# A change to a kernel

A Trainium2 kernel in Tile. Each change is traced through the code before it is run; then its result is given, and at the end why.

## The inputs

The reference program's inputs, by name, type and shape:

~~~text
L0_attn_x: float32 [4, 512, 128]
L0_attn_w_qkv: float32 [384, 128]
L0_attn_b_qkv: float32 [384]
L0_attn_w_out: float32 [128, 128]
L0_attn_b_out: float32 [128]
L0_ffn_Wg: float32 [128, 8]
L0_ffn_W1: float32 [8, 128, 256]
L0_ffn_b1: float32 [8, 256]
L0_ffn_W2: float32 [8, 256, 128]
L0_ffn_b2: float32 [8, 128]
L0_c: float32 [4, 128]
L0_wmod: float32 [128, 768]
L1_attn_Wq: float32 [128, 128]
L1_attn_Wk: float32 [128, 128]
L1_attn_Wv: float32 [128, 128]
L1_attn_Wo: float32 [128, 128]
L1_attn_bo: float32 [128]
L1_attn_betas: float32 [1, 4, 1, 1]
L1_attn_mem: float32 [4, 32, 32]
L1_attn_z: float32 [4, 32, 1]
L1_ffn_Wqkv: float32 [6, 128, 3072]
L1_ffn_q_scale: float32 [6, 64]
L1_ffn_k_scale: float32 [6, 64]
L1_ffn_Wo: float32 [6, 1024, 128]
L1_ffn_ln_g: float32 [6, 128]
L1_ffn_ln_b: float32 [6, 128]
L1_ffn_W1: float32 [6, 128, 682]
L1_ffn_b1: float32 [6, 682]
L1_ffn_W2: float32 [6, 341, 128]
L1_ffn_b2: float32 [6, 128]
L1_c: float32 [4, 128]
L1_wmod: float32 [128, 768]
~~~

## The kernel

This version passes the check below.

~~~python
from contextlib import ExitStack
import numpy as np
import concourse.bass as bass
import concourse.tile as tile
from concourse import mybir
from concourse._compat import with_exitstack
F32 = mybir.dt.float32
BF16 = mybir.dt.bfloat16
AF = mybir.ActivationFunctionType
ALU = mybir.AluOpType
AX = mybir.AxisListType
PSUM = bass.MemoryType.PSUM
B, S, D = 4, 512, 128
P = 128
NT = B * S
TB = S // P
H0, HD0 = 16, 8
KA = HD0 + 2
E, FH = 8, 256
H1, HD1 = 4, 32
DEPTH, HW, HDW, WIN = 6, 16, 64, 32
INNER = HW * HDW
NG = HW // 4
DI = int(D * 4 * 2 / 3)
FCH = [(c * P, min(P, DI - c * P)) for c in range((DI + P - 1) // P)]
HALF = HDW // 2
NWIN = S // WIN
UW = NWIN // 2
GK = 2 * WIN
EPS = 1e-5
NEG = -1e30
@with_exitstack
def adaln_kernel(ctx: ExitStack, tc: tile.TileContext, a: dict):
    nc = tc.nc
    mm = nc.tensor.matmul
    tr = nc.tensor.transpose
    act = nc.scalar.activation
    vec, pool_e = nc.vector, nc.gpsimd
    const = ctx.enter_context(tc.tile_pool(name="const", bufs=1))
    state = ctx.enter_context(tc.tile_pool(name="state", bufs=1))
    def load(src, shape, name, pool=const, q=None, **kw):
        t = pool.tile(list(shape), F32, name=name, **kw)
        (q or nc.sync).dma_start(t, src)
        return t
    xT = [state.tile([P, S], F32, name=f"xT{b}") for b in range(B)]
    zT = [state.tile([P, S], F32, name=f"zT{b}") for b in range(B)]
    wls = [ctx.enter_context(tc.tile_pool(name="wl0", bufs=1))]
    early = ctx.enter_context(ExitStack())
    ln = early.enter_context(tc.tile_pool(name="ln", bufs=4))
    wa = early.enter_context(tc.tile_pool(name="wa", bufs=1))
    moe = early.enter_context(tc.tile_pool(name="moe", bufs=2))
    def load_x(b):
        nc.sync.dma_start(xT[b], a["xT"][:, b * S : (b + 1) * S])
    load_x(0)
    def load_condition(n):
        return load(a[f"c{n}T"], [P, B], f"cT{n}", wa), load(a[f"wmod{n}"], [P, 6 * D], f"wmod{n}", moe, tag="h1")
    conds = [load_condition(0)]
    ident = load(a["ident"], [P, P], "ident")
    bo0 = load(a["bo0"], [P, 1], "bo0", wa)
    wqk = load(a["wqk0"], [P, 2, 4, P], "wqk0", wa)
    sb = load(a["sb0"], [P, 2, 5], "sb0", wa)
    cmask_f = load(a["cmask"], [P, P], "cmask_f", wa)
    wv = load(a["wv0"], [P, D], "wv0", wa)
    bv = wa.tile([P, D], F32, name="bv0")
    nc.sync.dma_start(bv, a["bv0"].broadcast_to([P, D]))
    load_x(1)
    mean_w = const.tile([P, P], F32, name="mean_w")
    pool_e.memset(mean_w, 1.0 / D)
    ones_w = const.tile([P, P], F32, name="ones_w")
    pool_e.memset(ones_w, 1.0)
    mhalf = const.tile([P, TB], F32, name="mhalf")
    pool_e.memset(mhalf, -0.5)
    ident_b = const.tile([P, P], BF16, name="ident_b")
    pool_e.tensor_copy(ident_b, ident)
    cmask_b = const.tile([P, P], BF16, name="cmask_b")
    pool_e.tensor_copy(cmask_b, cmask_f)
    wmask_b = const.tile([P, 2, UW, GK], BF16, name="wmask_b")
    zb = wa.tile([P, D], F32, name="zb")
    pool_e.memset(zb, 0.0)
    mz = wa.tile([P, D], F32, name="mz")
    pool_e.memset(mz, 0.0)
    g1 = wa.tile([P, 1], F32, name="g1")
    g1c = wa.tile([P, 1], F32, name="g1c")
    def load_layer(l):
        wl = wls[l % 2]
        wqkv = load(a["Wqkv"][l], [P, 3 * INNER], "wqkv2", wl)
        wo = load(a["Wo"][l].rearrange("(h p) d -> p h d", p=P), [P, 2 * NG, D], "wo2", wl)
        w1 = load(a["W1"][l], [P, 2 * DI], "w12", wl)
        w2 = wl.tile([P, len(FCH), D], F32, name="w22")
        for c, (r0, m) in enumerate(FCH):
            nc.sync.dma_start(w2[0:m, c, :], a["W2"][l, r0 : r0 + m, :])
        prm = load(a["prm"][l], [P, 13], "prm", wl)
        return wqkv, wo, w1, w2, prm
    layers = {}
    wo0 = wa.tile([P, D], F32, name="wo0")
    wg = wa.tile([P, E], F32, name="wg")
    low = wa.tile([P, E, E], F32, name="low")
    ew1 = wa.tile([P, E, FH], F32, name="ew1")
    ew2 = wa.tile([P, E, 2, D], F32, name="ew2")
    eb1 = wa.tile([P, E, 2], F32, name="eb1")
    eb2 = wa.tile([E, D], F32, name="eb2")
    wqkv1 = wa.tile([P, 3, D], F32, name="wqkv1")
    wo1 = wa.tile([P, D], F32, name="wo1")
    bo1 = wa.tile([P, 1], F32, name="bo1")
    gb = wa.tile([P, 1], F32, name="gb1")
    zin = wa.tile([P, 1], F32, name="zin")
    def load_second():
        load_x(2)
        for t, n in ((wo0, "wo0"), (wg, "wg"), (eb1, "eb1"), (eb2, "eb2")):
            nc.sync.dma_start(t, a[n])
        nc.sync.dma_start(low, a["low"].broadcast_to([P, E, E]))
        for t, n in ((ew1, "ew1"), (ew2, "ew2")):
            nc.sync.dma_start(t, a[n])
        load_x(3)
    def load_third():
        conds.append(load_condition(1))
        for t, n in ((bo1, "bo1"), (wqkv1, "wqkv1"), (wo1, "wo1")):
            nc.sync.dma_start(t, a[n])
        for h in range(H1):
            r = slice(h * HD1, (h + 1) * HD1)
            nc.sync.dma_start(mz[r, r], a["mem"][h])
            nc.sync.dma_start(zin[r, :], a["z"][h])
            nc.sync.dma_start(gb[r, :], a["betas"][:, h : h + 1].broadcast_to([HD1, 1]))
        wmask_f = load(a["wmask"], [P, 2, UW, GK], "wmask_f", moe, tag="h1")
        layers[0] = load_layer(0)
        return wmask_f
    def layernorm(src, ps, scale, bias, out):
        pm = ps.tile([P, S], F32, name="ln_ps", tag="small")
        mm(pm, mean_w, src, start=True, stop=True)
        xc = ln.tile([P, S], F32, name="ln_xc")
        vec.tensor_tensor(xc, src, pm, ALU.subtract)
        sq = ln.tile([P, S], F32, name="ln_sq")
        act(sq, xc, AF.Square)
        yield
        pv = ps.tile([P, S], F32, name="ln_ps", tag="small")
        for t in range(TB):
            mm(pv[:, t : t + 1], sq[:, t * P : (t + 1) * P], mean_w[:, 0:1], start=True, stop=True)
        rs = ln.tile([P, TB], F32, name="ln_rs")
        vec.tensor_scalar(rs, pv[:, 0:TB], EPS, None, ALU.add)
        pool_e.tensor_tensor(rs, rs, mhalf, ALU.pow)
        yield
        vec.tensor_tensor(
            sq.rearrange("p (t q) -> p t q", t=TB),
            ident.unsqueeze(1).broadcast_to([P, TB, P]),
            rs.unsqueeze(2).broadcast_to([P, TB, P]),
            ALU.mult,
        )
        yield False
        pb = ps.tile([P, S], F32, name="ln_ps", tag="small")
        mm(pb, ones_w, sq, start=True, stop=True)
        vec.tensor_tensor(xc, xc, pb, ALU.mult)
        pool_e.tensor_scalar(out, xc, scale, bias, ALU.mult, ALU.add)
        yield
    def run(pieces):
        for _ in pieces:
            pass
    def modulation(layer, ps):
        cT, wm = conds[layer]
        e = const.tile([P, B], F32, name=f"mod_e{layer}")
        act(e, cT, AF.Exp, scale=-1.0)
        vec.tensor_scalar(e, e, 1.0, None, ALU.add)
        vec.reciprocal(e, e)
        sl = const.tile([P, B], F32, name=f"mod_s{layer}")
        vec.tensor_tensor(sl, cT, e, ALU.mult)
        pm = ps.tile([P, S], F32, name="mod_ps", tag="small")
        for i in range(6):
            mm(pm[:, i * B : (i + 1) * B], wm[:, i * D : (i + 1) * D], sl, start=True, stop=True)
        mod = const.tile([P, 6, B], F32, name=f"mod{layer}")
        vec.tensor_copy(mod.rearrange("p s b -> p (s b)"), pm[:, 0 : 6 * B])
        yield
        for i in (1, 4):
            vec.tensor_scalar(mod[:, i, :], mod[:, i, :], 1.0, None, ALU.add)
        for i in (2, 5):
            g = mod[:, i, :]
            sg = const.tile([P, B], F32, name=f"mod_sg{layer}{i}")
            vec.tensor_scalar(sg, g, 0.0, 2.0, ALU.is_ge, ALU.mult)
            vec.tensor_scalar(sg, sg, -1.0, None, ALU.add)
            ab = const.tile([P, B], F32, name=f"mod_ab{layer}{i}")
            vec.scalar_tensor_tensor(ab, g, -1.0, g, ALU.mult, ALU.max)
            vec.tensor_scalar(ab, ab, 0.25, None, ALU.max)
            vec.tensor_tensor(g, sg, ab, ALU.mult)
        yield False
        return mod
    mods, gbos = {}, {}
    def col(layer, i, b):
        return mods[layer][:, i, b : b + 1]
    front = early.enter_context(ExitStack())
    front.enter_context(tc.manual_schedule())
    ps = front.enter_context(tc.tile_pool(name="ps0", bufs=1, space=PSUM))
    work = early.enter_context(tc.tile_pool(name="work0", bufs=2))
    io = early.enter_context(tc.tile_pool(name="io0", bufs=2))
    ps_s = front.enter_context(tc.tile_pool(name="ps0s", bufs=3, space=PSUM))
    ps_o = front.enter_context(tc.tile_pool(name="ps0o", bufs=1, space=PSUM))
    chain, rush, dense, norms = [], [], [], []
    def slot(*queues):
        for q in queues:
            for g in q[:1] if q is dense else sorted(q, key=lambda g: g is last[0]):
                try:
                    used = next(g) is not False
                except StopIteration:
                    q.remove(g)
                    continue
                if used:
                    last[0] = g
                    return True
        return False
    last = [None]
    done = set()
    def mark(name, pieces):
        yield from pieces
        done.add(name)
    def until(*names):
        while not done.issuperset(names):
            assert chain or rush or dense
            slot(rush, chain, dense)
            admit()
    rows = [slice(32 * g, 32 * g + 32) for g in range(4)]
    def attend(n, masks, left, right, last):
        ss = [ps_s.tile([P, 2, S], F32, name="s", tag="s") for _ in range(2)]
        for u in range(2):
            for x in range(2):
                mm(ss[u][:, x, masks[2]], masks[0], masks[1], start=True, stop=False, skip_group_check=True)
        for u in range(2):
            for x in range(2):
                g = rows[2 * u + x]
                mm(ss[u][:, x, :n], left(g), right(g), start=False, stop=last, skip_group_check=True)
        return ss
    def flow(b):
        yield from merge(b)
        yield from layernorm(xT[b], ps, col(0, 4, b), col(0, 3, b), zT[b])
        pl = ps.tile([P, S], F32, name="pl", tag="small")
        for t in range(TB):
            mm(pl[:, t * E : (t + 1) * E], zT[b][:, t * P : (t + 1) * P], wg, start=True, stop=True)
        pl3 = pl[:, 0 : TB * E].rearrange("p (t e) -> p t e", t=TB)
        nm = work.tile([P, TB], F32, name="r_nm")
        vec.reduce_max(nm, pl3, axis=AX.X, negate=True)
        ex = moe.tile([P, TB, E], F32, name="r_ex")
        vec.tensor_tensor(ex, pl3, nm.unsqueeze(2).broadcast_to([P, TB, E]), ALU.add)
        act(ex, ex, AF.Exp)
        yield
        cmp = work.tile([P, TB, E, E], F32, name="r_cmp", bufs=1)
        eq = work.tile([P, TB, E, E], F32, name="r_eq", bufs=1)
        yield False
        for t in range(TB):
            other = ex[:, t, :].unsqueeze(1).broadcast_to([P, E, E])
            own = ex[:, t, :].unsqueeze(2).broadcast_to([P, E, E])
            vec.tensor_tensor(cmp[:, t], other, own, ALU.is_gt)
            vec.tensor_tensor(eq[:, t], other, own, ALU.is_equal)
            pool_e.tensor_tensor(eq[:, t], eq[:, t], low, ALU.mult)
        yield False
        cf = cmp.rearrange("p t e f -> p (t e f)")
        vec.tensor_tensor(cf, cf, eq.rearrange("p t e f -> p (t e f)"), ALU.add)
        rank = work.tile([P, TB * E], F32, name="r_rank")
        vec.reduce_sum(rank, cmp.rearrange("p t e f -> p (t e) f"), axis=AX.X)
        exf = ex.rearrange("p t e -> p (t e)")
        vec.scalar_tensor_tensor(exf, rank, 1.5, exf, ALU.is_lt, ALU.mult)
        sm = work.tile([P, TB], F32, name="r_sm")
        vec.reduce_sum(sm, ex, axis=AX.X)
        vec.reciprocal(sm, sm)
        vec.tensor_tensor(ex, ex, sm.unsqueeze(2).broadcast_to([P, TB, E]), ALU.mult)
        yield False
        pt = ps.tile([P, S], F32, name="r_pt", tag="small")
        for t in range(TB):
            tr(pt[0:E, t * P : (t + 1) * P], ex[:, t, :], ident)
        sT = moe.tile([E, S], F32, name="sT")
        nc.scalar.copy(sT, pt[0:E, :])
        yield
        dense.append(experts(b, ex, sT))
    def experts(b, ex, sT):
        acc = moe.tile([P, TB, D], F32, name="acc")
        hid = {}
        def first(e):
            h1 = hid[e] = moe.tile([P, 2, S], F32, name="h1")
            p1 = ps_s.tile([P, 2, S], F32, name="p1", tag="s")
            for c in range(2):
                mm(p1[:, c, :], ew1[:, e, c * P : (c + 1) * P], zT[b], start=True, stop=True)
            for c in range(2):
                act(h1[:, c, :], p1[:, c, :], AF.Relu, bias=eb1[:, e, c : c + 1])
            yield
        py = ps.tile([P, TB, D], F32, name="yb", tag="small")
        for t in range(TB):
            mm(py[:, t, :], sT[:, t * P : (t + 1) * P], eb2, start=True, stop=True)
        vec.tensor_copy(acc, py)
        yield
        yield from first(0)
        for e in range(E):
            if e + 1 < E:
                yield from first(e + 1)
            h1 = hid.pop(e)
            py = ps.tile([P, TB, D], F32, name="ye", tag="small")
            for t in range(TB):
                for c in range(2):
                    mm(py[:, t, :], h1[:, c, t * P : (t + 1) * P], ew2[:, e, c, :], start=(c == 0), stop=(c == 1))
            for t in range(TB):
                vec.scalar_tensor_tensor(
                    acc[:, t, :], py[:, t, :], ex[:, t, e : e + 1], acc[:, t, :], ALU.mult, ALU.add
                )
            yield
        pt = ps.tile([P, S], F32, name="yt", tag="small")
        for t in range(TB):
            tr(pt[:, t * P : (t + 1) * P], acc[:, t, :], ident)
        vec.scalar_tensor_tensor(xT[b], pt, col(0, 5, b), xT[b], ALU.mult, ALU.add)
        yield
        norms.append(b)
    def norm1(b):
        yield from layernorm(xT[b], ps, col(1, 1, b), col(1, 0, b), zT[b])
        pool_e.tensor_scalar(xT[b], xT[b], gbos[1][:, b : b + 1], None, ALU.add)
    def modulate(layer, bo):
        mods[layer] = yield from modulation(layer, ps)
        g = gbos[layer] = const.tile([P, B], F32, name=f"gbo{layer}")
        vec.tensor_scalar(g, mods[layer][:, 2, :], bo, None, ALU.mult)
    def gates():
        act(g1, gb, AF.Exp, scale=-1.0)
        yield False
        vec.tensor_scalar(g1, g1, 1.0, None, ALU.add)
        vec.reciprocal(g1, g1)
        vec.tensor_scalar(g1c, g1, -1.0, 1.0, ALU.mult, ALU.add)
        for r in rows:
            vec.tensor_copy(zb[r, r], zin[r, :].broadcast_to([HD1, HD1]))
        yield False
    run(modulate(0, bo0))
    sbq = wa.tile([P, 4], F32, name="sbq")
    vec.tensor_scalar(sbq, sb[:, 0, 1:5], sb[:, 0, 0:1], None, ALU.mult)
    proj, peak, sums, mems, pend = {}, {}, {}, {}, []
    def exponentials(ss, n):
        pp = []
        for u in range(2):
            p = io.tile([P, 2, S], F32, name="p0", bufs=4)
            act(p[:, :, :n], ss[u][:, :, :n], AF.Exp)
            pp.append(p)
        return pp
    def turned(t):
        pt = ps.tile([P, S], F32, name="nt0", tag="small")
        tr(pt[0 : 4 * TB, 0:P], t.rearrange("p g t -> p (g t)"), ident)
        nt = work.tile([4 * TB, P], F32, name="ntS")
        vec.tensor_copy(nt, pt[0 : 4 * TB, 0:P])
        return nt
    class First:
        delay = 1
        def __init__(self, b, j):
            self.b, self.j = b, j
        def start(self):
            b, j = self.b, self.j
            if (b, j) == (0, 0):
                run(norm_in(0))
                chain.append(project(0))
                load_second()
            if j == 0 and b + 1 < B:
                chain.append(mark(("norm", b + 1), norm_in(b + 1)))
            if (b, j) == (0, 3):
                masks.append(load_third())
            if (b, j) == (1, 1):
                chain.extend([modulate(1, bo1), gates()])
            if j == 2 and b + 1 < B:
                until(("norm", b + 1))
                chain.insert(0, project(b + 1))
            until(("project", b, j))
            return True
        def maxima(self, qb):
            j, qk = self.j, proj[self.b][0]
            if qb == 0:
                self.peak = work.tile([P, 4, TB], F32, name="nm0", bufs=3)
            kl = (qb + 1) * P
            ss = attend(
                kl,
                (ident_b, cmask_b, slice(qb * P, kl)),
                lambda g: qk[g, 0, j, qb * P : kl],
                lambda g: qk[g, 1, j, :kl],
                True,
            )
            for u in range(2):
                vec.reduce_max(self.peak[:, 2 * u : 2 * u + 2, qb], ss[u][:, :, :kl], axis=AX.X, negate=True)
        def settle(self):
            pass
        def shift(self):
            nt = turned(self.peak)
            for g in range(4):
                r = 32 * g + KA
                nc.sync.dma_start(
                    proj[self.b][0][r : r + 1, 0, self.j, :].rearrange("p (t q) -> p t q", t=TB),
                    nt[g * TB : (g + 1) * TB, :],
                )
        def weights(self, kb):
            until(("values", self.b))
            j, qk = self.j, proj[self.b][0]
            k0 = kb * P
            ss = attend(
                S - k0,
                (cmask_b, ident_b, slice(0, P)),
                lambda g: qk[g, 1, j, k0 : k0 + P],
                lambda g: qk[g, 0, j, k0:],
                True,
            )
            return exponentials(ss, S - k0)
        def values(self, kb, pp):
            b, j = self.b, self.j
            if kb == 0:
                self.o = ps_o.tile([P, S], F32, name="o0", tag="o")
            k0 = kb * P
            for g in range(4):
                h0 = (4 * g + j) * (HD0 + 1)
                mm(
                    self.o[rows[g], k0:],
                    proj[b][1][:, kb, h0 : h0 + 32],
                    pp[g // 2][:, g % 2, : S - k0],
                    start=(kb == 0),
                    stop=(kb == TB - 1),
                    skip_group_check=True,
                )
            if kb == TB - 1:
                if b and j == 1:
                    until(("merge", b - 1))
                oS = work.tile([P, S], F32, name="oS0", bufs=5)
                nc.scalar.copy(oS, self.o)
                sums[b, j] = oS
                if j == 3:
                    done.add(("free", b))
                    (rush if b == B - 1 else chain).insert(0, flow(b))
    def norm_in(b):
        yield from layernorm(xT[b], ps, col(0, 1, b), col(0, 0, b), zT[b])
        pool_e.tensor_scalar(xT[b], xT[b], gbos[0][:, b : b + 1], None, ALU.add)
    def project(b):
        hT = zT[b]
        qk = io.tile([P, 2, 4, S], F32, name="qk0", bufs=3)
        v = io.tile([P, TB, H0 + 3, HD0 + 1], F32, name="v0")
        proj[b] = qk, v.rearrange("p t h d -> p t (h d)")
        for j in range(4):
            pp = ps_s.tile([P, 2, S], F32, name="pp", tag="s")
            for w in range(2):
                mm(pp[:, w, :], wqk[:, w, j, :], hT, start=True, stop=True)
            if j % 2 == 0:
                vec.tensor_scalar(
                    qk[:, 0, j, :], pp[:, 0, :], sb[:, 0, 1 + j : 2 + j], sb[:, 0, 0:1], ALU.add, ALU.mult
                )
                vec.tensor_scalar(qk[:, 1, j, :], pp[:, 1, :], sb[:, 1, 1 + j : 2 + j], None, ALU.add)
            else:
                act(qk[:, 0, j, :], pp[:, 0, :], AF.Identity, bias=sbq[:, j : j + 1], scale=sb[:, 0, 0:1])
                act(qk[:, 1, j, :], pp[:, 1, :], AF.Identity, bias=sb[:, 1, 1 + j : 2 + j])
            if j in (0, 3):
                js = slice(0, 1) if j == 0 else slice(1, 4)
                for w, row in ((0, HD0 + 1), (1, HD0)):
                    nc.sync.dma_start(qk[row::32, w, js, :], a["pos0"][w, :, js, :])
            if j in (0, 3):
                done.update(("project", b, x) for x in range(j + 1))
            yield
        pv = ps.tile([P, S], F32, name="pv0", tag="small")
        for t in range(TB):
            mm(pv[:, t * P : (t + 1) * P], hT[:, t * P : (t + 1) * P], wv, start=True, stop=True)
        pool_e.memset(v[:, :, H0:, :], 0.0)
        pool_e.memset(v[:, :, 0:H0, HD0 : HD0 + 1], 1.0)
        for t in range(TB):
            vec.tensor_tensor(
                v[:, t, 0:H0, 0:HD0],
                pv[:, t * P : (t + 1) * P].rearrange("p (h d) -> p h d", h=H0),
                bv.rearrange("p (h d) -> p h d", h=H0),
                ALU.add,
            )
        done.add(("values", b))
        yield
    def merge(b):
        os_ = [sums.pop((b, j)) for j in range(4)]
        oT = work.tile([P, S], F32, name="oT0", bufs=1)
        on = work.tile([P, TB, 4, 4, HD0], F32, name="on0", bufs=1)
        for y in range(0, TB, 2):
            pt = ps_s.tile([P, 2, 4, P], F32, name="ot0", tag="s")
            for t in range(2):
                for j in range(4):
                    tr(pt[:, t, j, :], os_[j][:, (y + t) * P : (y + t + 1) * P], ident)
            rr = work.tile([P, 2, 4, 4, 1], F32, name="rr0")
            for t in range(2):
                pg = pt[:, t].rearrange("p j (g e) -> p g j e", g=4)
                vec.reciprocal(rr[:, t], pg[:, :, :, HD0 : HD0 + 1])
                vec.tensor_tensor(on[:, y + t], pg[:, :, :, 0:HD0], rr[:, t].broadcast_to([P, 4, 4, HD0]), ALU.mult)
            yield
        done.add(("merge", b))
        to = ps.tile([P, S], F32, name="to0", tag="small")
        for t in range(TB):
            tr(to[:, t * P : (t + 1) * P], on[:, t].rearrange("p g j d -> p (g j d)"), ident)
        nc.scalar.copy(oT, to)
        yield
        py = ps.tile([P, S], F32, name="py0", tag="small")
        mm(py, wo0, oT, start=True, stop=True)
        vec.scalar_tensor_tensor(xT[b], py, col(0, 2, b), xT[b], ALU.mult, ALU.add)
        yield
    class Second:
        delay = 2
        def __init__(self, b):
            self.b = b
        def start(self):
            return ("project1", self.b) in done
        def maxima(self, qb):
            t = proj[1, self.b]
            if qb == 0:
                self.peak = work.tile([P, 4, TB], F32, name="nm0", bufs=3)
                self.sums = work.tile([P, 4, TB], F32, name="ls1")
            kl = (qb + 1) * P
            ss = attend(
                kl,
                (ident_b, cmask_b, slice(qb * P, kl)),
                lambda g: t[g, 0, qb * P : kl],
                lambda g: t[g, 1, :kl],
                True,
            )
            for u in range(2):
                vec.reduce_max(self.peak[:, 2 * u : 2 * u + 2, qb], ss[u][:, :, :kl], axis=AX.X, negate=True)
                for g in (2 * u, 2 * u + 1):
                    act(
                        t[:, 6, :kl],
                        ss[u][:, g % 2, :kl],
                        AF.Exp,
                        bias=self.peak[:, g, qb : qb + 1],
                        accum_out=self.sums[:, g, qb : qb + 1],
                    )
        def settle(self):
            act(self.sums, self.sums, AF.Ln)
            vec.tensor_tensor(self.peak, self.peak, self.sums, ALU.subtract)
        def shift(self):
            nt = turned(self.peak)
            for g in range(4):
                nc.sync.dma_start(
                    proj[1, self.b][32 * g : 32 * g + 1, 5, :].rearrange("p (t q) -> p t q", t=TB),
                    nt[g * TB : (g + 1) * TB, :],
                )
        def weights(self, kb):
            t = proj[1, self.b]
            k0 = kb * P
            n = S - k0
            ss = attend(
                n,
                (cmask_b, ident_b, slice(0, P)),
                lambda g: t[g, 1, k0 : k0 + P],
                lambda g: t[g, 0, k0:],
                False,
            )
            for g in range(4):
                r = slice(32 * g, 32 * g + 1)
                mm(ss[g // 2][:, g % 2, :n], ones_w[r, :], t[r, 5, k0:], start=False, stop=True, skip_group_check=True)
            return exponentials(ss, n)
        def values(self, kb, pp):
            b, t = self.b, proj[1, self.b]
            if kb == 0:
                self.o = ps_o.tile([P, S], F32, name="o1", tag="o")
            k0 = kb * P
            for g in range(4):
                mm(
                    self.o[rows[g], k0:],
                    t[:, 2, kb * P + 32 * g : kb * P + 32 * g + 32],
                    pp[g // 2][:, g % 2, : S - k0],
                    start=(kb == 0),
                    stop=(kb == TB - 1),
                    skip_group_check=True,
                )
            if kb == TB - 1:
                until(("memory", b))
                vec.scalar_tensor_tensor(t[:, 4, :], self.o, g1c, t[:, 4, :], ALU.mult, ALU.add)
                done.add(("free", B + b))
                chain.insert(0, output(b))
    def project1(b):
        t = proj[1, b] = io.tile([P, 8, S], F32, name="qk1", tag="qk0", bufs=3)
        pp = ps_s.tile([P, 2, S], F32, name="pp1", tag="s")
        for w in range(2):
            mm(pp[:, w, :], wqkv1[:, w, :], zT[b], start=True, stop=True)
        nc.scalar.copy(t[:, 0:2, :], pp)
        yield
        pv = ps.tile([P, S], F32, name="pv1", tag="small")
        for x in range(TB):
            ts = slice(x * P, (x + 1) * P)
            mm(pv[:, ts], zT[b][:, ts], wqkv1[:, 2, :], start=True, stop=True)
        vec.tensor_copy(t[:, 2, :], pv)
        pool_e.tensor_scalar(t[:, 3, :], t[:, 0, :], 0.0, None, ALU.min)
        done.add(("project1", b))
        chain.append(mark(("memory", b), memory(b)))
        yield
    def memory(b):
        t = proj[1, b]
        sq, om, rd = t[:, 3, :], t[:, 4, :], t[:, 7, :]
        act(sq, sq, AF.Exp)
        vec.scalar_tensor_tensor(sq, t[:, 0, :], 0.0, sq, ALU.max, ALU.add)
        yield False
        pd = ps.tile([P, S], F32, name="pd1", tag="small")
        mm(pd, zb, sq, start=True, stop=True)
        vec.tensor_scalar(rd, pd, 1e-6, None, ALU.add)
        yield
        for x in range(TB):
            ts = slice(x * P, (x + 1) * P)
            vec.reciprocal(rd[:, ts], rd[:, ts])
            yield False
        pm = ps.tile([P, S], F32, name="pm1", tag="small")
        mm(pm, mz, sq, start=True, stop=True)
        vec.scalar_tensor_tensor(om, pm, g1, rd, ALU.mult, ALU.mult)
        yield
    def output(b):
        py = ps.tile([P, S], F32, name="py1", tag="small")
        mm(py, wo1, proj[1, b][:, 4, :], start=True, stop=True)
        vec.scalar_tensor_tensor(xT[b], py, col(1, 2, b), xT[b], ALU.mult, ALU.add)
        yield
        yield from layernorm(xT[b], ps, col(1, 4, b), col(1, 3, b), zT[b])
    masks, waiting = [], list(range(B))
    def admit():
        if norms:
            b = norms.pop(0)
            (rush if b == B - 1 else chain).insert(0, mark(("norm1", b), norm1(b)))
        if waiting and done >= {("norm1", waiting[0]), ("free", waiting[0] + 1)}:
            (rush if waiting[0] == B - 1 else chain).insert(0, project1(waiting.pop(0)))
    units = [First(b, j) for b in range(B) for j in range(4)] + [Second(b) for b in range(B)]
    steps = [(u, s) for u in units for s in range(TB)]
    todo, late, ripe, turn_at, now = list(steps), [], [], {}, 0
    while todo or late or ripe or pend:
        admit()
        if todo and (todo[0][1] or todo[0][0].start()):
            u, s = todo.pop(0)
            u.maxima(s)
            if s == TB - 1:
                late.append((now + u.delay, u))
        tail = not isinstance(u, First)
        slot(*((chain, dense, rush) if tail else (dense, chain, rush)))
        if pend:
            x, kb, pp = pend.pop(0)
            x.values(kb, pp)
        if late and late[0][0] == now:
            x = late.pop(0)[1]
            x.shift()
            ripe += [(now + 2, x, kb) for kb in range(TB)]
        else:
            if late and late[0][0] == now + 1:
                late[0][1].settle()
            if tail or len(chain) > 1:
                slot(rush, *([dense, chain] if tail else [chain]))
        if ripe and ripe[0][0] <= now:
            _, x, kb = ripe.pop(0)
            pend.append((x, kb, x.weights(kb)))
        slot(*((rush, chain, dense) if tail or len(dense) < 2 else (rush, dense, chain)))
        if now == 24:
            pool_e.tensor_copy(wmask_b, masks.pop())
        now += 1
    while chain or rush or dense or norms:
        slot(rush, chain, dense)
        admit()
    early.close()
    with ExitStack() as ph:
        wls.append(ph.enter_context(tc.tile_pool(name="wl1", bufs=1)))
        cst = ph.enter_context(tc.tile_pool(name="cst2", bufs=1))
        work = ph.enter_context(tc.tile_pool(name="work2", bufs=2))
        one = ph.enter_context(tc.tile_pool(name="one2", bufs=1))
        cel = ph.enter_context(tc.tile_pool(name="cel2", bufs=4))
        att = ph.enter_context(tc.tile_pool(name="att2", bufs=2))
        ps_q = ph.enter_context(tc.tile_pool(name="ps2q", bufs=1, space=PSUM))
        ps_g = ph.enter_context(tc.tile_pool(name="ps2g", bufs=2, space=PSUM))
        ps_s = ph.enter_context(tc.tile_pool(name="ps2s", bufs=1, space=PSUM))
        ps_t = ph.enter_context(tc.tile_pool(name="ps2t", bufs=1, space=PSUM))
        ps_o = ph.enter_context(tc.tile_pool(name="ps2o", bufs=1, space=PSUM))
        ph.enter_context(tc.manual_schedule())
        def bank(name, shape=(P, S)):
            return ps_g.tile(list(shape), F32, name=name, tag="g")
        nsel = load(a["nsel"], [P, 32], "nsel", cst)
        eps_t = cst.tile([P, 1], F32, name="eps_t")
        pool_e.memset(eps_t, EPS)
        nsh_t = cst.tile([P, 1], F32, name="nsh_t")
        pool_e.memset(nsh_t, float(8.0 * np.log(2.0)))
        cells = [(l, b, j) for l in range(DEPTH) for b in range(B) for j in range(NG)]
        NC = len(cells)
        live, shifted, tabs = {}, {}, {}
        kts = [one.tile([P, 2, WIN + S], F32, name=f"kr{i}") for i in range(4)]
        vos = [one.tile([P, TB, 4 * HDW], F32, name=f"vo{i}") for i in range(3)]
        ves = [one.tile([P, TB, 4 * HDW], F32, name=f"ve{i}") for i in range(3)]
        xss = [one.tile([P, S], F32, name=f"xs{i}") for i in range(2)]
        xsf = one.tile([P, S], F32, name="xsf")
        for t in kts:
            pool_e.memset(t[:, :, 0:WIN], 0.0)
        for t in ves:
            pool_e.memset(t[64:96, 0, :], 0.0)
        for t in (*xss, xsf):
            pool_e.memset(t[64:P, 0:1], 0.0)
        def shift_in(b, xs):
            nc.sync.dma_start(xs[0:64, :], zT[b][0:64, :])
            nc.sync.dma_start(xs[64:P, 1:], zT[b][64:P, 0 : S - 1])
            return xs
        def load_rotations(l):
            t = tabs[l] = work.tile([P, 4, 2, S], F32, name="tabs")
            for h in range(2):
                nc.sync.dma_start(t[:, :, h, :], a["rope"])
        def rotations(l, w, h):
            t = tabs[l][:, 2 * w : 2 * w + 2, h, :]
            g = layers[l][4][:, 9 + 2 * w + h : 10 + 2 * w + h]
            pool_e.tensor_scalar(t, t, g, None, ALU.mult)
        def project(n, w):
            l, b, j = cells[n]
            d = live.setdefault(n, {})
            pq = d["pq"] = ps_q.tile([P, 2, S], F32, name="pq")
            for h in range(2):
                c0 = w * INNER + (2 * j + h) * P
                mm(pq[:, h, :], layers[l][0][:, c0 : c0 + P], shifted[b], start=True, stop=True)
        def rotate(n, w):
            d = live[n]
            t = tabs[cells[n][0]]
            if w == 0:
                r = d["q"] = cel.tile([P, 2, S], F32, name="qr")
            else:
                d["k"] = kts[n % 4]
                r = d["k"][:, :, WIN:]
            u = work.tile([P, 2, S], F32, name="ur", bufs=1)
            vec.tensor_tensor(r, d["pq"], t[:, 2 * w], ALU.mult)
            vec.tensor_tensor(u, d["pq"], t[:, 2 * w + 1], ALU.mult)
            pool_e.tensor_tensor(r[:, 0, :], r[:, 0, :], u[:, 1, :], ALU.subtract)
            pool_e.tensor_tensor(r[:, 1, :], r[:, 1, :], u[:, 0, :], ALU.add)
        def square(n, w):
            d = live[n]
            d["sq", w] = work.tile([P, 2, S], F32, name="sq")
            act(d["sq", w], d.pop("pq"), AF.Square)
        def norms(n):
            d = live[n]
            nb = bank("nb", (P, S // 2))
            for h in range(2):
                for w in range(2):
                    for x in range(2):
                        c = 32 * (2 * w + x)
                        mm(
                            nb[c : c + 32, :],
                            nsel,
                            d["sq", w][:, h, x * (S // 2) : (x + 1) * (S // 2)],
                            start=(h == 0),
                            stop=(h == 1),
                            skip_group_check=True,
                        )
            rn = att.tile([P, S // 2], F32, name="rn")
            vec.tensor_scalar(rn, nb, 1e-24, None, ALU.max)
            place("N")
            act(rn, rn, AF.Ln, scale=65536.0)
            place("L")
            act(rn, rn, AF.Exp, scale=-0.5, bias=nsh_t)
            place("X")
            rb = d["rb"] = work.tile([P, 2, S], F32, name="rb", bufs=1)
            for w in range(2):
                for x in range(2):
                    c = 32 * (2 * w + x)
                    nc.sync.dma_start(
                        rb[:, w, x * (S // 2) : (x + 1) * (S // 2)],
                        rn[c : c + 32, :].unsqueeze(1).broadcast_to([32, 4, S // 2]),
                    )
        def scale(n):
            d = live[n]
            for w, t in ((1, d["k"][:, :, WIN:]), (0, d["q"])):
                pool_e.tensor_tensor(t, t, d["rb"][:, w, :].unsqueeze(1).broadcast_to([P, 2, S]), ALU.mult)
        def values(n):
            l, b, j = cells[n]
            c0 = 2 * INNER + j * 4 * HDW
            vo, ve = live[n]["v"] = vos[n % 3], ves[n % 3]
            for y in range(0, TB, 2):
                pv = bank("pv2", (P, 2, 4 * HDW))
                for t in range(2):
                    mm(
                        pv[:, t, :],
                        shifted[b][:, (y + t) * P : (y + t + 1) * P],
                        layers[l][0][:, c0 : c0 + 4 * HDW],
                        start=True,
                        stop=True,
                    )
                nc.scalar.copy(vo[:, y : y + 2, :], pv)
            nc.sync.dma_start(ve[0:64], vo[32:96])
            nc.sync.dma_start(ve[96:P], vo[0:32])
            nc.sync.dma_start(ve[64:96, 1:], vo[96:P, 0 : TB - 1])
        def scores(n, u):
            d = live[n]
            q, k = d["q"], d["k"]
            if u == 0:
                d["s"] = ps_s.tile([P, 2, UW, GK], F32, name="s2")
            s = d["s"][:, :, 4 * u : 4 * u + 4, :]
            for w in range(2):
                m = wmask_b[:, 1 if u == 0 and w == 1 else 0, 0:4, :]
                mm(s[:, w], ident_b, m, start=True, stop=False, skip_group_check=True)
            for i in range(4):
                for h in range(2):
                    for w in range(2):
                        t0 = (u * UW + 2 * i + (w + i + 1) % 2) * WIN
                        for x in range(4):
                            r, c = slice(32 * x, 32 * x + 32), 32 * ((x + w) % 4)
                            mm(
                                s[c : c + 32, w, i, :],
                                q[r, h, t0 : t0 + WIN],
                                k[r, h, t0 : t0 + GK],
                                start=False,
                                stop=(h == 1),
                                skip_group_check=True,
                            )
            nm = att.tile([P, 2, 4], F32, name="nm2")
            vec.reduce_max(nm, s, axis=AX.X)
            p = d["p", u] = att.tile([P, UW, GK], F32, name="p2")
            vec.tensor_tensor(
                p.rearrange("p (i w) k -> p w i k", w=2),
                s,
                nm.unsqueeze(3).broadcast_to([P, 2, 4, GK]),
                ALU.subtract,
            )
        def exponential(n, u):
            p = live[n]["p", u]
            act(p, p, AF.Exp)
        def normalise(n, u):
            p = live[n]["p", u]
            sm = att.tile([P, UW], F32, name="sm2")
            vec.reduce_sum(sm, p, axis=AX.X)
            vec.reciprocal(sm, sm)
            vec.tensor_tensor(p, p, sm.unsqueeze(2).broadcast_to([P, UW, GK]), ALU.mult)
        def turn(n, u):
            p = live[n].pop(("p", u))
            pt = ps_t.tile([P, 4, P], F32, name="pt2", tag="pt2")
            for i in range(4):
                tr(pt[:, i, :], p[:, 2 * i : 2 * i + 2, :].rearrange("p w k -> p (w k)"), ident)
            pT = live[n]["pT", u] = att.tile([P, 4, P], F32, name="pT2")
            nc.scalar.copy(pT, pt)
        def weigh(n, u):
            d = live[n]
            pT = d.pop(("pT", u))
            po = [ps_o.tile([P, 2, 4, WIN], F32, name="po2"), ps_t.tile([P, 2, 4, WIN], F32, name="po2b", tag="pt2")]
            for i in range(4):
                for x in range(4):
                    c = 64 * (x % 2)
                    for w in range(2):
                        r = slice(64 * w, 64 * w + 64)
                        c1 = 32 * ((x + w) % 4)
                        mm(
                            po[w][c : c + 64, x // 2, i, :],
                            d["v"][(w + i) % 2][r, 2 * u + i // 2, 64 * x : 64 * x + 64],
                            pT[r, i, c1 : c1 + 32],
                            start=True,
                            stop=True,
                        )
            if u == 0:
                d["o"] = cel.tile([P, 2, 2, S // 2], F32, name="oT2", bufs=3)
            o = d["o"][:, u].rearrange("p h (a w q) -> p (h a) w q", w=4, q=WIN)
            for w in range(2):
                y = po[w].rearrange("p h (a b) q -> p (h a) b q", b=2)
                nc.scalar.copy(o[:, :, 0::3, :] if w else o[:, :, 1:3, :], y)
        def output(n):
            l, b, j = cells[n]
            py = bank("py2")
            for y in range(4):
                o = live[n - 1 + y // 2]["o"]
                mm(py, layers[l][1][:, 2 * j - 2 + y, :], o[:, :, y % 2, :], start=(y == 0), stop=(y == 3))
            vec.tensor_tensor(zT[b], zT[b], py, ALU.add)
            del live[n - 1], live[n]
            if j == NG - 1:
                feeds.append(feed(l, b))
        def feed(l, b):
            _, _, w1, w2, prm = layers[l]
            def hidden(w, c):
                t = bank("phf")
                r0, m = FCH[c]
                mm(t[0:m], w1[:, w * DI + r0 : w * DI + r0 + m], xn, start=True, stop=True)
                return t
            def gelu(c, t):
                m = FCH[c][1]
                act(ge[c][0:m], t[0:m], AF.Gelu, bias=prm[0:m, 3 + c : 4 + c])
            def gate(c, t):
                m = FCH[c][1]
                vec.scalar_tensor_tensor(ge[c][0:m], t[0:m], prm[0:m, c : c + 1], ge[c][0:m], ALU.add, ALU.mult)
            yield "Z"
            shift_in(b, xsf)
            yield "B"
            pm = bank("lm")
            mm(pm, mean_w, xsf, start=True, stop=True)
            xc = one.tile([P, S], F32, name="l_xc")
            vec.tensor_tensor(xc, xsf, pm, ALU.subtract)
            yield "D"
            sq = one.tile([P, S], F32, name="ge0")
            act(sq, xc, AF.Square)
            yield "N"
            pv = bank("lv")
            mm(pv, mean_w, sq, start=True, stop=True)
            yield "L"
            act(sq, pv, AF.Ln, bias=eps_t)
            yield "X"
            act(sq, sq, AF.Exp, scale=-0.5)
            yield "A"
            xn = xc
            vec.tensor_tensor(xc, xc, sq, ALU.mult)
            vec.tensor_scalar(xn, xc, prm[:, 6:7], prm[:, 7:8], ALU.mult, ALU.add)
            yield "B"
            ge = [one.tile([P, S], F32, name=f"ge{c}") for c in range(3)]
            t0, t1 = hidden(1, 0), hidden(1, 1)
            yield "D"
            gelu(0, t0)
            gelu(1, t1)
            yield "B"
            t0, t1 = hidden(1, 2), hidden(0, 2)
            yield "D"
            gelu(2, t0)
            yield "C"
            gate(2, t1)
            yield "A"
            for c in range(2):
                gate(c, hidden(0, c))
            yield "B"
            py = bank("pyf")
            for y, c in enumerate((2, 0, 1)):
                m = FCH[c][1]
                mm(py, w2[0:m, c, :], ge[c][0:m], start=(y == 0), stop=(y == 2))
            vec.scalar_tensor_tensor(zT[b], py, prm[:, 8:9], zT[b], ALU.add, ALU.add)
            if l == DEPTH - 1:
                vec.scalar_tensor_tensor(xT[b], zT[b], col(1, 5, b), xT[b], ALU.mult, ALU.add)
                nc.sync.dma_start(a["outT"][:, b * S : (b + 1) * S], xT[b])
        feeds, running = [], []
        def place(name):
            if not running and feeds:
                g = feeds.pop(0)
                running[:] = [g, next(g)]
            if running and running[1] == name:
                try:
                    running[1] = next(running[0])
                except StopIteration:
                    running.clear()
        turns = [(2, 3, 0, 0), (3, 0, 0, 1), (3, 1, 1, 0), (3, 2, 1, 1)]
        load_rotations(0)
        for _, _, w, h in turns:
            rotations(0, w, h)
        for n in range(-4, NC + 1):
            nx = n + 3 if 0 <= n + 3 < NC else None
            here = 0 <= n < NC
            if here:
                scores(n, 0)
            if 0 <= n + 1 < NC:
                scale(n + 1)
            if n > 0:
                weigh(n - 1, 1)
            if here:
                exponential(n, 0)
            if 0 <= n + 2 < NC:
                norms(n + 2)
            elif n + 2 >= NC:
                for name in "NLX":
                    place(name)
            place("C")
            if nx is not None:
                l, b, j = cells[nx]
                if l + 1 < DEPTH:
                    if (b, j) == (2, 0):
                        layers[l + 1] = load_layer(l + 1)
                    if (b, j) == (2, 1):
                        load_rotations(l + 1)
                project(nx, 0)
            if here:
                normalise(n, 0)
            if nx is not None:
                rotate(nx, 0)
            if n > 0 and cells[n - 1][2] % 2 == 1:
                output(n - 1)
            place("Z")
            if n + 4 < NC and cells[n + 4][2] == 0:
                b = cells[n + 4][1]
                shifted[b] = shift_in(b, xss[b % 2])
            if here:
                scores(n, 1)
            if nx is not None:
                square(nx, 0)
            if 0 <= n + 2 < NC:
                values(n + 2)
            if here:
                exponential(n, 1)
            place("A")
            if here:
                turn(n, 0)
                normalise(n, 1)
            if nx is not None:
                project(nx, 1)
                rotate(nx, 1)
            if here:
                weigh(n, 0)
            place("B")
            if here:
                turn(n, 1)
            if nx is not None:
                square(nx, 1)
                l, b, j = cells[nx]
                for b1, j1, w, h in turns:
                    if (b1, j1) == (b, j) and l + 1 < DEPTH:
                        rotations(l + 1, w, h)
            place("D")
        while feeds or running:
            for name in "NLXCZABD":
                place(name)
def _constants():
    f = np.float32
    i, j = np.arange(P)[:, None], np.arange(P)[None, :]
    cmask = np.where(j <= i, 0.0, NEG).astype(f)
    q, k = (np.arange(P) % WIN)[:, None], np.arange(GK)[None, :]
    band = (q <= k) & (k <= q + WIN)
    wmask = np.empty((P, 2, UW, GK), f)
    wmask[:] = np.where(band, 0.0, NEG)[:, None, None, :]
    wmask[:, 1, 0] = np.where(band & (k >= WIN), 0.0, NEG)
    t = np.arange(S, dtype=f)
    pos = np.broadcast_to(np.stack([-t, t])[:, None, None, :], (2, 4, 4, S))
    sel = np.zeros((E, E, P), f)
    sel[np.arange(E), np.arange(E)] = 1.0
    low = (np.arange(E)[None, :] < np.arange(E)[:, None]).astype(f)[None]
    half = np.arange(0, HDW, 2, dtype=f)
    inv_freq = (f(1.0) / f(10000.0) ** (half / f(HDW))).astype(f)
    fr = (t[:, None] * inv_freq[None, :]).astype(f)
    base = ((half + f(0.4 * HDW)) / f(1.4 * HDW)).astype(f)
    power = ((t - f(S // 2)) / f(WIN // 2)).astype(f)
    sc = (base[None, :] ** power[:, None]).astype(f)
    tabs = [np.cos(fr) * sc * f(8.0), np.sin(fr) * sc * f(8.0), np.cos(fr) / sc, np.sin(fr) / sc]
    rope = np.stack([np.tile(x.astype(f).T, (4, 1)) for x in tabs], 1)
    nsel = (np.arange(P)[:, None] // 32 == np.arange(32)[None, :] // 8).astype(f)
    return {
        "ident": np.eye(P, dtype=f),
        "cmask": cmask,
        "wmask": wmask,
        "pos0": pos,
        "sel": sel,
        "low": low,
        "rope": rope,
        "nsel": nsel,
    }
def _layout(i):
    f = np.float32
    o = _constants()
    o["xT"] = i["L0_attn_x"].reshape(NT, D).T
    for n in range(2):
        o[f"c{n}T"] = i[f"L{n}_c"].T
        o[f"wmod{n}"] = i[f"L{n}_wmod"]
    w, bq = i["L0_attn_w_qkv"], i["L0_attn_b_qkv"]
    wqk, sb = np.zeros((D, 2, 4, P), f), np.zeros((P, 2, 5), f)
    for g in range(4):
        r = 32 * g
        sb[r : r + HD0, 0, 0], sb[r : r + HD0, 1, 0] = 1.0 / np.sqrt(f(HD0)), 1.0
        sb[r + HD0, 0, :], sb[r + HD0 + 1 : r + HD0 + 3, 1, :] = 1.0, 1.0
    for x in range(2):
        for h in range(H0):
            g, j = divmod(h, 4)
            r = slice(x * D + h * HD0, x * D + (h + 1) * HD0)
            wqk[:, x, j, 32 * g : 32 * g + HD0] = w[r].T
            sb[32 * g : 32 * g + HD0, x, 1 + j] = bq[r]
    o["wqk0"], o["sb0"] = wqk, sb
    o["wv0"], o["bv0"] = w[2 * D :].T, bq[None, 2 * D :]
    o["wo0"], o["bo0"] = i["L0_attn_w_out"].T, i["L0_attn_b_out"][:, None]
    o["wg"] = i["L0_ffn_Wg"]
    o["ew1"] = i["L0_ffn_W1"].transpose(1, 0, 2)
    o["ew2"] = i["L0_ffn_W2"].reshape(E, 2, P, D).transpose(2, 0, 1, 3)
    o["eb1"] = i["L0_ffn_b1"].reshape(E, 2, P).transpose(2, 0, 1)
    o["eb2"] = i["L0_ffn_b2"]
    o["wqkv1"] = np.stack([i[f"L1_attn_W{x}"].T for x in "qkv"], 1)
    o["wo1"], o["bo1"] = i["L1_attn_Wo"].T, i["L1_attn_bo"][:, None]
    o["betas"], o["mem"], o["z"] = i["L1_attn_betas"].reshape(1, H1), i["L1_attn_mem"], i["L1_attn_z"]
    for n in ("Wo", "W1", "W2"):
        o[n] = i[f"L1_ffn_{n}"]
    w = i["L1_ffn_Wqkv"].reshape(DEPTH, D, 3, NG, 4, 2, HALF)
    w = np.concatenate([w[:, :, :2].swapaxes(4, 5).reshape(DEPTH, D, -1), w[:, :, 2].reshape(DEPTH, D, -1)], 2)
    o["Wqkv"] = w
    prm = np.zeros((DEPTH, P, 13), f)
    for n in range(2):
        for h in range(2):
            prm[:, :, 9 + 2 * n + h] = np.tile(i[f"L1_ffn_{'qk'[n]}_scale"][:, h * HALF : (h + 1) * HALF], (1, 4))
    for c, (r0, m) in enumerate(FCH):
        prm[:, :m, c] = i["L1_ffn_b1"][:, r0 : r0 + m]
        prm[:, :m, 3 + c] = i["L1_ffn_b1"][:, DI + r0 : DI + r0 + m]
    prm[:, :, 6], prm[:, :, 7], prm[:, :, 8] = i["L1_ffn_ln_g"], i["L1_ffn_ln_b"], i["L1_ffn_b2"]
    o["prm"] = prm
    return {k: np.ascontiguousarray(v) for k, v in o.items()}
def kernel(**inputs):
    import concourse.bacc as bacc
    from concourse.bass_utils import run_bass_kernel_spmd
    arrays = _layout({k: np.asarray(v) for k, v in inputs.items()})
    nc = bacc.Bacc("TRN2", target_bir_lowering=False, num_devices=1)
    args = {
        k: nc.dram_tensor(f"in_{k}_dram", v.shape, mybir.dt.from_np(v.dtype), kind="ExternalInput").ap()
        for k, v in arrays.items()
    }
    args["outT"] = nc.dram_tensor("out_0_dram", (D, NT), F32, kind="ExternalOutput").ap()
    with tile.TileContext(nc) as tc:
        adaln_kernel(tc, args)
    r = run_bass_kernel_spmd(nc, [{f"in_{k}_dram": v for k, v in arrays.items()}], core_ids=[0])
    return np.ascontiguousarray(r.results[0]["out_0_dram"].T).reshape(B, S, D)
~~~

## The check

Each version is built for the chip and then run in the instruction-level simulator with its race detector on. The run must end, and the outputs must be finite and agree with the reference within bounds. A version can fail by a data race, a semaphore race, a deadlock, NaN or inf, wrong values, a read of memory that it has not written, or a refusal by the build. The simulator fills memory that was never written with NaN and refuses most reads of bytes that still belong to an earlier tile. Tile gives a tile its slot at its first write; tiles of one tag take their slots in the order in which the code first writes them, while other ready work may be reordered; a deadlock over slots is found when the kernel is built.

## Change 1, to the kernel above

~~~diff
--- before.py
+++ after.py
@@ -217,13 +217,14 @@
     rows = [slice(32 * g, 32 * g + 32) for g in range(4)]
     def attend(n, masks, left, right, last):
         ss = [ps_s.tile([P, 2, S], F32, name="s", tag="s") for _ in range(2)]
-        for u in range(2):
-            for x in range(2):
-                mm(ss[u][:, x, masks[2]], masks[0], masks[1], start=True, stop=False, skip_group_check=True)
+        if masks:
+            for u in range(2):
+                for x in range(2):
+                    mm(ss[u][:, x, masks[2]], masks[0], masks[1], start=True, stop=False, skip_group_check=True)
         for u in range(2):
             for x in range(2):
                 g = rows[2 * u + x]
-                mm(ss[u][:, x, :n], left(g), right(g), start=False, stop=last, skip_group_check=True)
+                mm(ss[u][:, x, :n], left(g), right(g), start=not masks, stop=last, skip_group_check=True)
         return ss
     def flow(b):
         yield from merge(b)
@@ -327,6 +328,8 @@
         for u in range(2):
             p = io.tile([P, 2, S], F32, name="p0", bufs=4)
             act(p[:, :, :n], ss[u][:, :, :n], AF.Exp)
+            d = p[:, :, 0:P]
+            pool_e.affine_select(d, d, [[0, 2], [1, P]], ALU.is_ge, 0.0, base=0, channel_multiplier=-1)
             pp.append(p)
         return pp
     def turned(t):
@@ -386,7 +389,7 @@
             k0 = kb * P
             ss = attend(
                 S - k0,
-                (cmask_b, ident_b, slice(0, P)),
+                None,
                 lambda g: qk[g, 1, j, k0 : k0 + P],
                 lambda g: qk[g, 0, j, k0:],
                 True,
@@ -527,7 +530,7 @@
             n = S - k0
             ss = attend(
                 n,
-                (cmask_b, ident_b, slice(0, P)),
+                None,
                 lambda g: t[g, 1, k0 : k0 + P],
                 lambda g: t[g, 0, k0:],
                 False,
@@ -706,22 +709,16 @@
         def square(n, w):
             d = live[n]
             d["sq", w] = work.tile([P, 2, S], F32, name="sq")
-            act(d["sq", w], d.pop("pq"), AF.Square)
+            sq = d["sq", w]
+            act(sq, d.pop("pq"), AF.Square)
+            pool_e.tensor_tensor(sq[:, 0, :], sq[:, 0, :], sq[:, 1, :], ALU.add)
         def norms(n):
             d = live[n]
             nb = bank("nb", (P, S // 2))
-            for h in range(2):
-                for w in range(2):
-                    for x in range(2):
-                        c = 32 * (2 * w + x)
-                        mm(
-                            nb[c : c + 32, :],
-                            nsel,
-                            d["sq", w][:, h, x * (S // 2) : (x + 1) * (S // 2)],
-                            start=(h == 0),
-                            stop=(h == 1),
-                            skip_group_check=True,
-                        )
+            for w in range(2):
+                for x in range(2):
+                    c = 32 * (2 * w + x)
+                    mm(nb[c : c + 32, :], nsel, d["sq", w][:, 0, x * (S // 2) : (x + 1) * (S // 2)], start=True, stop=True)
             rn = att.tile([P, S // 2], F32, name="rn")
             vec.tensor_scalar(rn, nb, 1e-24, None, ALU.max)
             place("N")
~~~

### Trace

1. Hunks in order.
 - `attend`: the mask matmuls run only `if masks`, and the score matmuls take `start=not masks`. Touches the `ps_s` tiles `[P, 2, S]`, tag "s", two banks each.
 - `exponentials`: adds a GpSimd `affine_select` in place on `p[:, :, 0:P]`, pool `io`, tag "p0", four slots.
 - `First.weights` and `Second.weights`: pass `None` in place of the mask tuple.
 - `square`: adds a GpSimd add of `sq[:, 1, :]` into `sq[:, 0, :]`.
 - `norms`: four matmuls instead of eight, each `start=True, stop=True`, into `nb`. No pool, tag or shape is resized.

2. Does `attend` still open each accumulation correctly? The two `maxima` callers pass a three-item tuple, which is truthy, so `start` is False after the mask matmul, as before. The `weights` callers pass `None`, so `start` is True. One tile holds 2 x 512 fp32, and `x` selects a whole 2 KiB bank. At kb = 0, n = 512 and the whole bank is written; at kb = 2, n = 256; at kb = 3, n = 128. Each bank receives exactly one `start=True` write, by row group g = 2u + x, so no second start clears another group's bits. The Trainium skill's PSUM page says that `first_mm` clears the bank over the written quadrants and then overwrites, which is what is wanted here.

3. In `Second.weights`, `last` is False and `mm(ss[g // 2][:, g % 2, :n], ones_w[r, :], t[r, 5, k0:], start=False, stop=True, ...)` follows. It covers the same n columns of the same bank, with row 32g of the same row group. The bits were set by the score matmul, so the shift is added. Different row groups land in different banks. This closes.

4. Is the select's triangle the right way round? The old mask was `cmask_b` as stationary operand and `ident_b` as moving operand, giving out[m, c] = cmask[c, m], which is zero where m <= c and -1e30 elsewhere. Here m is the key offset on the partition and c the query offset. The select evaluates 0·x + c - m, `ALU.is_ge` zero, keeping c >= m and filling 0.0 otherwise. With m = 0 every column stays; with m = 127 only c = 127 stays. That matches. The pattern `[[0, 2], [1, P]]` matches the two free dims, 2 and 128. At kb = 3 the tile holds columns 0:128 only, exactly what the select reads. The operand is fp32 in SBUF, so GpSimd may touch it. Nothing printed contradicts the positional order pattern, compare, fill.

5. Ordering of the select: ScalarE writes `p`, GpSimd rewrites its first 128 columns, then `values` reads `pp[g // 2]`. All go through one tile object, so the dependencies are tracked. Four "p0" slots serve two per step, with `pend` emptied before the next `weights`, so no slot cycle arises.

6. What does the exponential now see above the diagonal? Formerly those scores carried -1e30 and came out 0. Now they reach `act(p[:, :, :n], ss[u][:, :, :n], AF.Exp)` raw. Their size in the first layer must be computed.
 - Query row HD0 is 1: `sb[r + HD0, 0, :]` sets scale and bias to 1, and wqk there is zero.
 - Query row HD0 + 1 is -t, by the DMA `for w, row in ((0, HD0 + 1), (1, HD0))` from `pos0`.
 - Key row HD0 is t, and key rows HD0 + 1 and HD0 + 2 are 1.
 - Query row KA = HD0 + 2 is the negated maximum, written by `shift`.
 The score is therefore q·k/sqrt(8) + (t_key - t_query) - max, with slope 1 for every head. On causal pairs the distance term is at most 0; above the diagonal it is positive.

7. Numbers for kb = 0, key offset 127, query 0. `maxima(0)` takes its maximum for query 0 over key 0 alone, the rest being masked, so the shift is minus that head's s(0,0). The exponent becomes 127 + s(0,127) - s(0,0). The s terms come from eight-wide dot products of normalised inputs divided by sqrt(8), a few units for ordinary weights. fp32 exp overflows above about 88.7. For query 0, keys from about 89 to 127 overflow. The last block, kb = 3, has the same offsets: query 384 and key 511 give +127, less a maximum that is at least s(384,384). So every diagonal block of every first-layer head writes inf into `p`.

8. Does the select rescue it? It fills 0.0 at m > c and comes after the activation, so if it is a true select the inf is gone before `values` and the outputs would be finite. But ScalarE has already produced inf in an SBUF tile, and GpSimd reads inf as input. A value that is inf on the way is among the listed failures. Whether the simulator tests every instruction's result or only outputs is not printed; the listing of inf as a failure weighs for the former.

9. The second layer: no distance term, and the shift is -(max + ln sum). Future scores exceed the causal maximum by only the spread of q·k over 32 dims, so overflow is unlikely there.

10. `square` and `norms`: ScalarE writes both halves of `sq`, then GpSimd does `sq[:, 0, :] + sq[:, 1, :]` into half 0, elementwise at identical addresses. Both operands lie in SBUF. `norms` reads `d["sq", w][:, 0, ...]`, N = 256, at c = 0, 32, 64, 96. Each write is a single complete group in its own quadrant, so `start=True` clears only that quadrant's bits. The sum over h moves from PSUM to SBUF with only rounding differences. The two "sq" slots cover w = 0 and w = 1 of one cell: `square(nx, 0)` comes after `norms(n + 2)` in the trip, so the previous pair is consumed first. The name `sq` hides nothing outside. This holds.

11. Weighing: banks, triangle direction, ordering and the norm rewrite all close. The fault left is the unmasked exponent reaching about +127 in the first layer, certain on every schedule, first at `weights(0)` of unit (0, 0). It should be stopped as inf on the way. The alternative is a pass, should only outputs be examined, because the select discards those entries.

Verdict before the run: it produces NaN or inf (chance of passing: 30 in 100).

### Result

The version produced NaN or inf.

~~~text
NonfiniteError: dt.float32@s_362_set:[[1024, 128], [1, 1024]]_acted has 1495 nonfinite elements, 1.140594482421875%
~~~

## Trying a fix

Step 7 found this fault, left open by step 8. The message's 1024 elements on 128 partitions fit `p` at kb = 0. Two heads with key at least 89 past query give 2 x 780 = 1560, near the reported 1495. A bound before `AF.Exp` serves both layers.

~~~diff
--- before.py
+++ after.py
@@ -328,4 +328,6 @@
         for u in range(2):
             p = io.tile([P, 2, S], F32, name="p0", bufs=4)
+            s = ss[u][:, :, 0:P]
+            vec.tensor_scalar(s, s, 60.0, None, ALU.min)
             act(p[:, :, :n], ss[u][:, :, :n], AF.Exp)
             d = p[:, :, 0:P]
~~~

Causal scores sit near or below 0 after the shift, so a bound of 60 leaves them alone. Entries above the diagonal reach at most about 1.1e26, and the select clears them. VectorE gains one fp32 in-place pass over PSUM between the matmuls and the activation, with no new tile. The remaining risk is a second fault in the select's form or in `norms`, which the first run may not have reached. Chance of passing: 87 in 100.

The patched version passed the check.

The pass confirms that bounding the diagonal block before `AF.Exp` removes the nonfinite result and that the `affine_select` and `norms` rewrites stand beside it in one passing version; the patched version was not run on a chip. It cures the overflow and keeps every hunk. It gives up a direct handover from TensorE to ScalarE: VectorE's pass now stands between them. Giving `cmask_b` back to the two `weights` calls would also keep the exponent in range, but it would take back the hunks that moved the mask behind the exponential.

## Why change 1 failed

The deciding rule comes from the check's message: an activation's own result has to be finite, even where a later instruction discards it. `affine_select` works on what `AF.Exp` has already written, so it comes too late. Before the change `cmask_b` added -1e30 to those scores, and Exp gave 0 there. On a chip (not run) it stays open what Exp gives for a finite input this large and whether the select discards an inf cleanly, so harm is unclear.

The trace in hindsight. Step 7 decided it, with 127 + s(0,127) - s(0,0) against 88.7 and 39 keys (89 to 127) for query 0.

Step 8 left open whether a result on the way is tested; the message settles that for activations. Step 7's "every diagonal block of every first-layer head" goes further than the run shows, which reports one tile. The "few units" for q·k was a guess, and the count fits it. Step 9's "unlikely" for the second layer stays untested, since the patched version bounds that layer too. The rewrite of step 10 stands in the patched version, which passed.

To carry over. When a mask moves from before an exponential to after it, compute the largest unmasked exponent with the bias rows and the shift actually used, and compare it with 88.7 for fp32.
